# Ordering of the reused `y_b` buffers (residual plus second FFN bias) on the vector engine in the FFN phase

A Trainium2 kernel in raw Bass, reviewed for correctness before it was run.

## The reference

~~~python
import numpy as np
import jax
import jax.numpy as jnp
def _softmax(x, axis=-1):
    return jax.nn.softmax(x, axis=axis)
def _gelu(x):
    return jax.nn.gelu(x, approximate=True)
def _silu(x):
    return jax.nn.silu(x)
def _sigmoid(x):
    return jax.nn.sigmoid(x)
def _layernorm(x, axis=-1, eps=1e-05):
    m = jnp.mean(x, axis=axis, keepdims=True)
    v = jnp.var(x, axis=axis, keepdims=True)
    return (x - m) / jnp.sqrt(v + eps)
def _scatter_add(tgt, idx, src, axis=0):
    return tgt.at[idx].add(src)
def _segment_sum(src, seg, n):
    return jax.ops.segment_sum(src, seg, n)
kernel_name = 'mk_metaformer_d1_conv_nhwc768_r4_41262d'
def setup_inputs(seed: int=0):
    np.random.seed(seed)
    _w = jnp.asarray
    def _rec_inputs():
        import jax
        import jax.numpy as jnp
        _gk = jax.random.key(seed)
        x = -0.0005963 + 1.001 * jax.random.normal(jax.random.fold_in(_gk, 1), (4, 32, 32, 192), jnp.float32)
        return x
    x = _rec_inputs()
    def _L0_conv_setup():
        import jax, jax.numpy as jnp
        import numpy as np
        B, H, W, C = (4, 32, 32, 192)
        NH = 12
        HD = C // NH
        def _get_rel_pos(q_size, k_size, rel_pos):
            q_coords = jnp.arange(q_size)[:, None] * max(k_size / q_size, 1.0)
            k_coords = jnp.arange(k_size)[None, :] * max(q_size / k_size, 1.0)
            rel = (q_coords - k_coords + (k_size - 1) * max(q_size / k_size, 1.0)).astype(jnp.int32)
            return rel_pos[rel]
        key = jax.random.key(seed)
        ks = jax.random.split(key, 12)
        s = 1.0 / np.sqrt(C)
        return {'hidden_states': jax.random.normal(ks[0], (B, H, W, C), jnp.float32), 'Wq': jax.random.normal(ks[1], (C, C), jnp.float32) * s, 'bq': jax.random.normal(ks[2], (C,), jnp.float32) * 0.02, 'Wk': jax.random.normal(ks[3], (C, C), jnp.float32) * s, 'bk': jax.random.normal(ks[4], (C,), jnp.float32) * 0.02, 'Wv': jax.random.normal(ks[5], (C, C), jnp.float32) * s, 'bv': jax.random.normal(ks[6], (C,), jnp.float32) * 0.02, 'Wp': jax.random.normal(ks[7], (C, C), jnp.float32) * s, 'bp': jax.random.normal(ks[8], (C,), jnp.float32) * 0.02, 'rel_h': jax.random.normal(ks[9], (2 * H - 1, HD), jnp.float32) * 0.02, 'rel_w': jax.random.normal(ks[10], (2 * W - 1, HD), jnp.float32) * 0.02}
    _L0_conv_all = _L0_conv_setup()
    _L0_conv_in = {k: v for k, v in _L0_conv_all.items() if k in ('Wq', 'bq', 'Wk', 'bk', 'Wv', 'bv', 'Wp', 'bp', 'rel_h', 'rel_w')}
    del _L0_conv_all
    def _L0_ffn_setup():
        import jax, jax.numpy as jnp
        import numpy as np
        QN, QP = (-8, 7)
        def round_pass(x):
            return x + jax.lax.stop_gradient(jnp.round(x) - x)
        def _quant_act(x, alpha_a):
            a = alpha_a.mean()
            return round_pass(jnp.clip(x / a, QN, QP))
        def _quant_w(w, alpha_w):
            return round_pass(jnp.clip(w / alpha_w[:, None], QN, QP))
        key = jax.random.key(seed)
        ks = jax.random.split(key, 9)
        B, S, D, H = (16, 256, 192, 768)
        def unif(k, shape):
            return jax.random.uniform(k, shape, jnp.float32, 0.02, 0.1)
        return {'x0': jax.random.normal(ks[0], (B, S, D), jnp.float32), 'w1': jax.random.normal(ks[1], (H, D), jnp.float32) * 0.02, 'b1': jax.random.normal(ks[2], (H,), jnp.float32) * 0.02, 'alpha_w1': unif(ks[3], (H,)), 'alpha_a1': unif(ks[4], (D,)), 'w2': jax.random.normal(ks[5], (D, H), jnp.float32) * 0.02, 'b2': jax.random.normal(ks[6], (D,), jnp.float32) * 0.02, 'alpha_w2': unif(ks[7], (D,)), 'alpha_a2': unif(ks[8], (H,))}
    _L0_ffn_all = _L0_ffn_setup()
    _L0_ffn_in = {k: v for k, v in _L0_ffn_all.items() if k in ('w1', 'b1', 'alpha_w1', 'alpha_a1', 'w2', 'b2', 'alpha_w2', 'alpha_a2')}
    del _L0_ffn_all
    return {'x': x, 'L0_conv_Wq': _L0_conv_in['Wq'], 'L0_conv_bq': _L0_conv_in['bq'], 'L0_conv_Wk': _L0_conv_in['Wk'], 'L0_conv_bk': _L0_conv_in['bk'], 'L0_conv_Wv': _L0_conv_in['Wv'], 'L0_conv_bv': _L0_conv_in['bv'], 'L0_conv_Wp': _L0_conv_in['Wp'], 'L0_conv_bp': _L0_conv_in['bp'], 'L0_conv_rel_h': _L0_conv_in['rel_h'], 'L0_conv_rel_w': _L0_conv_in['rel_w'], 'L0_ffn_w1': _L0_ffn_in['w1'], 'L0_ffn_b1': _L0_ffn_in['b1'], 'L0_ffn_alpha_w1': _L0_ffn_in['alpha_w1'], 'L0_ffn_alpha_a1': _L0_ffn_in['alpha_a1'], 'L0_ffn_w2': _L0_ffn_in['w2'], 'L0_ffn_b2': _L0_ffn_in['b2'], 'L0_ffn_alpha_w2': _L0_ffn_in['alpha_w2'], 'L0_ffn_alpha_a2': _L0_ffn_in['alpha_a2']}
def reference(x, L0_conv_Wq, L0_conv_bq, L0_conv_Wk, L0_conv_bk, L0_conv_Wv, L0_conv_bv, L0_conv_Wp, L0_conv_bp, L0_conv_rel_h, L0_conv_rel_w, L0_ffn_w1, L0_ffn_b1, L0_ffn_alpha_w1, L0_ffn_alpha_a1, L0_ffn_w2, L0_ffn_b2, L0_ffn_alpha_w2, L0_ffn_alpha_a2):
    import jax
    import jax.numpy as jnp
    def _L0_conv_ref(hidden_states, Wq, bq, Wk, bk, Wv, bv, Wp, bp, rel_h, rel_w):
        import jax, jax.numpy as jnp
        import numpy as np
        B, H, W, C = (4, 32, 32, 192)
        NH = 12
        HD = C // NH
        def _get_rel_pos(q_size, k_size, rel_pos):
            q_coords = jnp.arange(q_size)[:, None] * max(k_size / q_size, 1.0)
            k_coords = jnp.arange(k_size)[None, :] * max(q_size / k_size, 1.0)
            rel = (q_coords - k_coords + (k_size - 1) * max(q_size / k_size, 1.0)).astype(jnp.int32)
            return rel_pos[rel]
        b, h, w, c = hidden_states.shape
        hw = h * w
        x = hidden_states.reshape(b, hw, c)
        def heads(t):
            return t.reshape(b, hw, NH, HD).transpose(0, 2, 1, 3).reshape(b * NH, hw, HD)
        q = heads(x @ Wq + bq)
        k = heads(x @ Wk + bk)
        v = heads(x @ Wv + bv)
        attn = jnp.einsum('bqd,bkd->bqk', q, k) / np.sqrt(HD)
        Rh = _get_rel_pos(h, h, rel_h)
        Rw = _get_rel_pos(w, w, rel_w)
        rq = q.reshape(b * NH, h, w, HD)
        rel_bias_h = jnp.einsum('bhwc,hkc->bhwk', rq, Rh)
        rel_bias_w = jnp.einsum('bhwc,wkc->bhwk', rq, Rw)
        attn = (attn.reshape(b * NH, h, w, h, w) + rel_bias_h[:, :, :, :, None] + rel_bias_w[:, :, :, None, :]).reshape(b * NH, hw, hw)
        attn = jax.nn.softmax(attn, axis=-1)
        out = jnp.einsum('bqk,bkd->bqd', attn, v)
        out = out.reshape(b, NH, h, w, HD).transpose(0, 2, 3, 1, 4).reshape(b, h, w, c)
        return out @ Wp + bp
    def _L0_ffn_ref(x0, w1, b1, alpha_w1, alpha_a1, w2, b2, alpha_w2, alpha_a2):
        import jax, jax.numpy as jnp
        import numpy as np
        QN, QP = (-8, 7)
        def round_pass(x):
            return x + jax.lax.stop_gradient(jnp.round(x) - x)
        def _quant_act(x, alpha_a):
            a = alpha_a.mean()
            return round_pass(jnp.clip(x / a, QN, QP))
        def _quant_w(w, alpha_w):
            return round_pass(jnp.clip(w / alpha_w[:, None], QN, QP))
        xq = _quant_act(x0, alpha_a1)
        wq1 = _quant_w(w1, alpha_w1)
        x1 = jnp.einsum('bsd,hd->bsh', xq, wq1)
        x1 = x1 * alpha_w1 * alpha_a1.mean() + b1
        x1 = jax.nn.gelu(x1, approximate=False)
        x1 = jnp.clip(x1, -10.0, 10.0)
        hq = _quant_act(x1, alpha_a2)
        wq2 = _quant_w(w2, alpha_w2)
        x2 = jnp.einsum('bsh,dh->bsd', hq, wq2)
        x2 = x2 * alpha_w2 * alpha_a2.mean() + b2
        return x2
    def _gn(v, G=32, eps=1e-05):
        B_, H_, W_, C_ = v.shape
        g = v.reshape(B_, H_, W_, G, C_ // G)
        m = jnp.mean(g, axis=(1, 2, 4), keepdims=True)
        s = jnp.var(g, axis=(1, 2, 4), keepdims=True)
        return ((g - m) / jnp.sqrt(s + eps)).reshape(v.shape)
    def _ln_c(v, eps=1e-06):
        m = jnp.mean(v, axis=-1, keepdims=True)
        s = jnp.var(v, axis=-1, keepdims=True)
        return (v - m) / jnp.sqrt(s + eps)
    def _ln_t(v, eps=1e-05):
        m = jnp.mean(v, axis=-1, keepdims=True)
        s = jnp.var(v, axis=-1, keepdims=True)
        return (v - m) / jnp.sqrt(s + eps)
    def _to_tokens(v):
        B_, H_, W_, C_ = v.shape
        return v.reshape(B_, H_ * W_, C_)
    def _from_tokens(t, like):
        return t.reshape(like.shape)
    x = x + _L0_conv_ref(_ln_c(x), L0_conv_Wq, L0_conv_bq, L0_conv_Wk, L0_conv_bk, L0_conv_Wv, L0_conv_bv, L0_conv_Wp, L0_conv_bp, L0_conv_rel_h, L0_conv_rel_w)
    t = _to_tokens(x)
    t = t + _L0_ffn_ref(_ln_t(t), L0_ffn_w1, L0_ffn_b1, L0_ffn_alpha_w1, L0_ffn_alpha_a1, L0_ffn_w2, L0_ffn_b2, L0_ffn_alpha_w2, L0_ffn_alpha_a2)
    x = _from_tokens(t, x)
    return x
_drawn_inputs = setup_inputs
def setup_inputs(seed=0):
    import zlib
    import numpy as np
    out = dict(_drawn_inputs(seed))
    spreads = {}
    factors = {'L0_conv_bq': 23.13,
     'L0_conv_bk': 200.0,
     'L0_conv_rel_h': 8.0,
     'L0_conv_rel_w': 8.0,
     'L0_ffn_b1': 44.136,
     'L0_ffn_alpha_w1': 21.672,
     'L0_ffn_b2': 2.737,
     'L0_ffn_alpha_w2': 22.84,
     'L0_ffn_alpha_a2': 200.0,
     'L0_conv_bp': 2.695,
     'L0_ffn_w1': 8.0,
     'L0_ffn_w2': 8.0}
    for name, (base, spread) in spreads.items():
        noise = np.random.default_rng([zlib.crc32(name.encode()), seed]).standard_normal(out[name].shape)
        drawn = base * np.exp(spread * noise) if base else spread * noise
        out[name] = jnp.asarray(drawn.astype(out[name].dtype))
    for name, factor in factors.items():
        out[name] = (out[name] * factor).astype(out[name].dtype)
    return out
~~~

## The kernel before

This version failed with a data race:

~~~text
RaceCondition: Single-core race (core 0)
WRITE(ff_y_b0) without proper synchronization with prior op READ(ff_y_b0) which is DVE instruction #1349, but this WRITE is only synchronized with DVE instructions through #1348.
Prior Instruction I-11775 : DVE TensorTensor wait:S[ff_yb_done]>=1 out=[dt.float32@ff_res0_set:[[768, 128], [1, 768]]] in=[dt.float32@ff_ffn0_set:[[768, 128], [1, 768]], dt.float32@ff_y_b0_set:[[768, 128], [1, 768]]] op=AluOpType.add  update:S[ff_res_done]++1
Current Instruction I-11777 : DVE TensorTensor wait:S[ff_y_done]>=3 out=[dt.float32@ff_y_b0_set:[[768, 128], [1, 768]]] in=[dt.float32@ff_y0_set:[[768, 128], [1, 768]], dt.float32@op_mix_q0_set+4608:[[10240, 128], [0, 4], [1, 192]]] op=AluOpType.add  update:S[ff_yb_done]++1
~~~

Parts that the change does not touch are left out, as marked.

~~~python
from contextlib import ExitStack
import concourse.bass as bass
from concourse import mybir
F32 = mybir.dt.float32
F16 = mybir.dt.float16
BF16 = mybir.dt.bfloat16
ALU = mybir.AluOpType
ACT = mybir.ActivationFunctionType
AX_X = mybir.AxisListType.X
P = 128
BATCH, GRID, C = 4, 32, 192
SEQ = GRID * GRID
TOKENS = BATCH * SEQ
NH = 12
HD = C // NH
QUAD = 4
NQUAD = NH // QUAD
QC = QUAD * HD
UNITS = BATCH * NQUAD
REL = 2 * GRID - 1
HALF = C // 2
GROUP = 512
TILES = GROUP // P
GROUPS = TOKENS // GROUP
HID = 768
HT = HID // P
KT = SEQ // P
SLOT = 32
PER = 8
CHUNKS = GRID // PER
BLK = GRID // 2
MAGIC = 1.5 * 2.0 ** 23
QN, QP = -8.0, 7.0
# ... lines 34 to 43 left out
FIRST, LAST = Group(0, 0), Group(GROUPS // 2 - 1, 1)
# ... lines 45 to 47 left out
class Phase:
# ... lines 49 to 55 left out
    def sb(self, name, shape, dt):
        return self.stack.enter_context(self.nc.sbuf_tensor(f"{self.name}_{name}", shape, dt))
    def ps(self, name, shape, dt):
        return self.stack.enter_context(self.nc.psum_tensor(f"{self.name}_{name}", shape, dt))
    def sem(self, name):
        return self.stack.enter_context(self.nc.semaphore(f"{self.name}_{name}"))
# ... lines 62 to 73 left out
class Operands(Keep):
    VARIANTS = 5
    TILE_ORDER = (2, 3, 4, 5, 6, 7, 0, 1)
    VARIANT_OF = (3, 4, 0, 0, 1, 1, 2, 2)
    SEGMENTS = ((3, 0, P), (4, P, P), (0, 2 * P, 2 * P), (1, 4 * P, 2 * P), (2, 6 * P, 2 * P))
    A_AT, MAX_ROW, B_AT = 4 * HD, 4 * HD + 2 * BLK, 4 * HD + 2 * BLK + 2
    N_LOADS = 4 + 4 + 1 + 2 * (4 + 5)
    N_HOT = 5
# ... lines 82 to 159 left out
    def load_bias(self, sp, u, i):
        ROW, COL = 0, 1
# ... lines 162 to 173 left out
class FfnInputs(Keep):
    N_PARAMS = 3 + NH
# ... lines 176 to 256 left out
def phase_project(nc, x, wq, bq, wk, bk, wv, bv, tables, ops, prepare, qk_dram, v_dram):
    with Phase(nc, "pr") as ph:
# ... lines 259 to 287 left out
        COL_TABLE_AT = ((1, 2), (GROUPS - 2, 1), (GROUPS - 1, 1), (GROUPS - 1, 2))
# ... lines 289 to 450 left out
def phase_rel_bias(nc, tables, bias_dram, ops, prepare):
    RING = 3
    TURN_AFTER = 4
# ... lines 454 to 557 left out
def phase_attention(nc, ops, ffn_in, out_dram):
    STEPS = 2 * KT
    LAG = 2
    PRING = 4
    PIECES = QUAD * KT * 2
    PER_STEP = PIECES // STEPS
    LEAD = 3
    RING = 3
    with Phase(nc, "at") as ph:
        mix_q, mix_k, v_u, ident, ident16, sum_pick = ops.mix_q, ops.mix_k, ops.v_u, ops.ident, ops.ident16, ops.sum_pick
        MAX_ROW, TILE_ORDER = ops.MAX_ROW, ops.TILE_ORDER
# ... lines 569 to 596 left out
        BEFORE_FIRST = Unit(-1, -1, -1)
# ... lines 598 to 603 left out
        JOIN_AT, TURN_AT = {}, {}
# ... lines 605 to 608 left out
        O_AT = (LAG - 1, KT + LAG - 1)
        SUMS_AT = (O_AT[0] + 1, O_AT[1] + 1)
        SPREAD_AT = (SUMS_AT[0] + 1, SUMS_AT[1] + 1)
        BEFORE, AFTER = (0, 1, 1, 2, 2), 3
# ... lines 613 to 919 left out
            places.append(area[:, 0:n])
            area = area[:, n:]
        self.w1_f = places[0].rearrange("p (t c) -> p t c", c=C)
        self.aa2_row, self.aa1_row, self.aw1_sb, self.inv_w1 = places[1:5]
        self.w2_f = ops.spare[0:HALF, 0:2 * HID].rearrange("p (h c) -> p h c", h=2)
        wide1, wide2 = (v[:, :, :, :].bitcast(BF16).rearrange("p k h e -> p (k h e)") for v in ops.v_u[1:])
        self.w1_q = wide1[:, 0:HT * C].rearrange("p (t c) -> p t c", c=C)
        self.w2_q = wide2[0:HALF, 0:2 * HID].rearrange("p (h c) -> p h c", h=2)
    def __call__(self, ph):
        self.ident = ph.sb("ident", [P, P], BF16)
        self.w_ps = ph.ps("w_ps", [P, 2, 2 * GROUP], BF16)
        return self
    def pool(self, pool):
        make_identity(pool, self.ident, self.zeroed, self.ident_made)
    def load(self, sp):
        w1, aw1, aa1, w2, aw2, aw2_cols, aa2 = self.dram
        for dst, src in ((self.w1_f[:, :, :], w1.rearrange("(t p) c -> p t c", p=P)), (self.w2_f[:, :, :], w2.rearrange("(h p) c -> p h c", h=2)),
                         (self.aw1_sb[:, :], aw1), (self.aw2_sb[:, :], aw2_cols), (self.s2_row[:, :], aw2.partition_broadcast(P)),
                         (self.aa1_row[:, :], aa1.partition_broadcast(P)), (self.aa2_row[:, :], aa2.partition_broadcast(P))):
            sp.dma_start(dst, src).then_inc(self.params_in, 16)
    def chain(self, dve, ins):
        ins.then_inc(self.chained, 1)
        self.links += 1
        dve.wait_ge(self.chained, self.links)
    def scales(self, dve):
        step, link = self.step, lambda ins: self.chain(dve, ins)
        dve.wait_ge(self.params_in, 16 * 7)
        link(dve.reciprocal(self.inv_w1[:, :], self.aw1_sb[:, :]))
        link(dve.reciprocal(self.inv_w2[:, :], self.aw2_sb[:, :]))
        link(dve.tensor_reduce(step[:, 0:1], self.aa1_row[:, :], AX_X, ALU.add))
        link(dve.tensor_reduce(step[:, 1:2], self.aa2_row[:, :], AX_X, ALU.add))
        link(dve.tensor_scalar(step[:, 2:3], step[:, 0:1], 1.0 / C, None, ALU.mult))
        link(dve.tensor_scalar(step[:, 3:4], step[:, 1:2], 1.0 / HID, None, ALU.mult))
        link(dve.reciprocal(step[:, 4:6], step[:, 2:4]))
        link(dve.tensor_scalar(self.s1[:, :], self.aw1_sb[:, :], step[:, 2:3], None, ALU.mult))
        link(dve.tensor_scalar(self.s2_row[:, :], self.s2_row[:, :], step[:, 3:4], None, ALU.mult))
        for at, edge, limit, op in ((0, 10.0, QP, ALU.min), (1, -10.0, QN, ALU.max)):
            link(dve.tensor_scalar(self.bound[:, at:at + 1], self.inv_a2, edge, MAGIC, ALU.mult, ALU.add))
            link(dve.tensor_scalar(self.bound[:, 2 + at:3 + at], self.bound[:, at:at + 1], MAGIC + limit, None, op))
    def quantise(self, dve, which):
        raw, out, inv = ((self.w1_f, self.w1_q, self.inv_w1), (self.w2_f, self.w2_q, self.inv_w2))[which]
        for i in range(raw.shape[1]):
            last = dve.tensor_scalar(raw[:, i, :], raw[:, i, :], inv[:, i:i + 1], MAGIC, ALU.mult, ALU.add)
        self.chain(dve, last)
        self.chain(dve, dve.tensor_scalar(raw, raw, MAGIC + QP, MAGIC + QN, ALU.min, ALU.max))
        dve.tensor_scalar(out, raw, -MAGIC, None, ALU.add).then_inc(self.quantised, 1)
    def turn(self, pe, which):
        pe.wait_ge(self.quantised, which + 1)
        if which == 0:
            pe.wait_ge(self.ident_made, 1)
            for h in range(2):
                for t in range(HT):
                    last = pe.transpose(self.w_ps[0:HALF, h, t * P:(t + 1) * P], self.w1_q[:, t, h * HALF:(h + 1) * HALF], self.ident[:, :])
        else:
            pe.wait_ge(self.copied, 1)
            for t in range(HT):
                for h in range(2):
                    last = pe.transpose(self.w_ps[:, t // 3, t % 3 * 256 + h * HALF:t % 3 * 256 + (h + 1) * HALF],
                                        self.w2_q[:, h, t * P:(t + 1) * P], self.ident[0:HALF, 0:HALF])
        last.then_inc(self.turned, 1)
    def finish(self, dve, which):
        dve.wait_ge(self.turned, which + 1)
        if which == 0:
            dve.tensor_copy(self.w1_t[:, :, :], self.w_ps[0:HALF, :, 0:HID]).then_inc(self.copied, 1)
        else:
            for i in range(2):
                dve.tensor_copy(self.w2_t[:, 3 * i:3 * i + 3, :],
                                self.w_ps[:, i, 0:HID].rearrange("p (t c) -> p t c", c=256)[:, :, 0:C])
def phase_ffn(nc, ffn_in, wt, out):
    with Phase(nc, "ff") as ph:
        wp_sb, b2_row, b1_sb, x_in, att = ffn_in.wp_sb, ffn_in.b2_row, ffn_in.b1_sb, ffn_in.x_in, ffn_in.att
        params_in, x_loaded, att_loaded, N_PARAMS = ffn_in.params_in, ffn_in.x_loaded, ffn_in.att_loaded, ffn_in.N_PARAMS
        ident = ph.sb("ident", [P, P], BF16)
        magic = ph.sb("magic", [P, 1], F32)
        half_neg = ph.sb("half_neg", [P, TILES], F32)
        eps = ph.sb("eps", [P, TILES], F32)
        y = [ph.sb(f"y{s}", [P, TILES, C], F32) for s in range(2)]
        y_b = [ph.sb(f"y_b{s}", [P, TILES, C], F32) for s in range(2)]
        stats = [ph.sb(f"stats{s}", [P, TILES, 6], F32) for s in range(2)]
        meanvar = [ph.sb(f"meanvar{s}", [P, TILES, 2], F32) for s in range(2)]
        var_eps = [ph.sb(f"var_eps{s}", [P, TILES], F32) for s in range(2)]
        rstd = [ph.sb(f"rstd{s}", [P, 3, TILES], F32) for s in range(2)]
        y_n = ph.sb("y_n", [P, TILES, C], F32)
        y_r = ph.sb("y_r", [P, TILES, C], F32)
        y_q = [ph.sb(f"y_q{s}", [P, TILES, C], BF16) for s in range(2)]
        y_t = [ph.sb(f"y_t{s}", [HALF, 2, GROUP], BF16) for s in range(2)]
        y_i = ph.sb("y_i", [P, TILES, C], BF16)
        lowest = ph.sb("lowest", [P, 1], F32)
        hid = ph.sb("hid", [P, HT, GROUP], F32)
        hid_i = ph.sb("hid_i", [P, HT, GROUP], BF16)
        hid_r = ph.sb("hid_r", [P, HT, GROUP], F32)
        hid_q = [ph.sb(f"hid_q{s}", [P, HT, GROUP], BF16) for s in range(2)]
        ffn = [ph.sb(f"ffn{s}", [P, TILES, C], F32) for s in range(2)]
        res = [ph.sb(f"res{s}", [P, TILES, C], F32) for s in range(2)]
        p_ps = ph.ps("p_ps", [P, TILES, 256], F32)
        t_ps = ph.ps("t_ps", [P, 2, GROUP], BF16)
        h_ps = [ph.ps(f"h_ps{i}", [P, GROUP], F32) for i in range(3)]
        f_ps = ph.ps("f_ps", [P, TILES, 256], F32)
        zeroed, ident_made, pool_consts, magic_made = (ph.sem(n) for n in ("zeroed", "ident_made", "pool_consts", "magic_made"))
        lowest_made = ph.sem("lowest_made")
        stored = [ph.sem(f"stored{s}") for s in range(2)]
        proj_done, y_done, yb_done, stats_done, aggr_done, eps_done, pow_done, newton = (
            ph.sem(n) for n in ("proj_done", "y_done", "yb_done", "stats_done", "aggr_done", "eps_done", "pow_done", "newton"))
        yn_done, yr_done, yi_done, yq_done, t_done, yt_ready = (
            ph.sem(n) for n in ("yn_done", "yr_done", "yi_done", "yq_done", "t_done", "yt_ready"))
        h_done, gelu_done, round_done, bound_done, hq_done = (
            ph.sem(n) for n in ("h_done", "gelu_done", "round_done", "bound_done", "hq_done"))
        f_done, scaled, res_done = (ph.sem(n) for n in ("f_done", "scaled", "res_done"))
        block = ph.block()
        out_v = out.rearrange("(n t p) c -> n p t c", t=TILES, p=P)
        half_h = HT // 2
        @block.sync
        def _(sp):
            def store(g):
                sp.wait_ge(res_done, g.n + 1)
                sp.dma_start(out_v[bass.ds(g.n, 1), :, :, :].rearrange("n p t c -> (n p) t c"), res[g.s][:, :, :]).then_inc(stored[g.s], 16)
            def emit(g):
                if not (g.last or g.after(1).last):
                    sp.wait_ge(y_done, g.n + 1)
                    ffn_in.load(sp, g.after(2))
                if not (g.first or g.after(-1).first):
                    store(g.after(-2))
            each_group(sp, emit)
            store(LAST.after(-1))
            store(LAST)
            for s in range(2):
                sp.wait_ge(stored[s], 16 * (GROUPS // 2))
        @block.gpsimd
        def _(pool):
            make_identity(pool, ident, zeroed, ident_made)
            pool.memset(eps[:, :], 1e-5).then_inc(pool_consts, 1)
            pool.memset(half_neg[:, :], -0.5).then_inc(pool_consts, 1)
            pool.wait_ge(pool_consts, 2)
            pool.wait_ge(params_in, 16 * N_PARAMS)
            def inverse_std(g):
                pool.wait_ge(aggr_done, g.n + 1)
                pool.tensor_tensor(out=var_eps[g.s][:, :], in0=meanvar[g.s][:, :, 1], in1=eps[:, :], op=ALU.add).then_inc(eps_done, 1)
                pool.wait_ge(eps_done, g.n + 1)
                pool.tensor_tensor(out=rstd[g.s][:, 0, :], in0=var_eps[g.s][:, :], in1=half_neg[:, :], op=ALU.pow).then_inc(pow_done, 1)
            inverse_std(FIRST)
            inverse_std(FIRST.after(1))
            def emit(g):
                if not (g.last or g.after(1).last):
                    inverse_std(g.after(2))
            each_group(pool, emit)
        @block.vector
        def _(dve):
            def residual(g):
                st, mv, rs = stats[g.s], meanvar[g.s], rstd[g.s]
                dve.wait_ge(x_loaded[g.s], (g.it + 1) * 16)
                dve.wait_ge(proj_done, g.n + 1)
                dve.tensor_tensor(y[g.s][:, :, :], p_ps[:, :, 0:C], x_in[g.s][:, :, :], ALU.add).then_inc(y_done, 1)
                dve.wait_ge(y_done, g.n + 1)
                for t in range(TILES):
                    last = dve.bn_stats(st[:, t, :], y[g.s][:, t, :])
                last.then_inc(stats_done, 1)
                dve.wait_ge(stats_done, g.n + 1)
                dve.memset(rs[:, 1, :], 0.0)
                for t in range(TILES):
                    last = dve.bn_aggr(mv[:, t, :], st[:, t, :])
                last.then_inc(aggr_done, 1)
            def normalise(g):
                mv, rs = meanvar[g.s], rstd[g.s]
                dve.wait_ge(pow_done, g.n + 1)
                r0, r1, r2 = (rs[:, i, :] for i in range(3))
                dve.tensor_tensor(r1, r0, r0, ALU.mult).then_inc(newton, 1)
                dve.wait_ge(newton, g.n * 3 + 1)
                dve.scalar_tensor_tensor(out=r2, in0=r1, scalar=-0.5, in1=var_eps[g.s][:, :], op0=ALU.mult, op1=ALU.mult).then_inc(newton, 1)
                dve.wait_ge(newton, g.n * 3 + 2)
                dve.scalar_tensor_tensor(out=r1, in0=r2, scalar=1.5, in1=r0, op0=ALU.add, op1=ALU.mult).then_inc(newton, 1)
                dve.wait_ge(newton, g.n * 3 + 3)
                for t in range(TILES):
                    last = dve.tensor_scalar(y_n[:, t, :], y[g.s][:, t, :], mv[:, t, 0:1], rs[:, 1, t:t + 1], ALU.subtract, ALU.mult)
                last.then_inc(yn_done, 1)
                dve.wait_ge(yn_done, g.n + 1)
                dve.tensor_scalar(y_r[:, :, :], y_n[:, :, :], wt.inv_a1, MAGIC, ALU.mult, ALU.add).then_inc(yr_done, 1)
                dve.wait_ge(yr_done, g.n + 1)
                dve.tensor_scalar(y_i[:, :, :], y_r[:, :, :], MAGIC + QP, -MAGIC, ALU.min, ALU.add).then_inc(yi_done, 1)
                dve.wait_ge(yi_done, g.n + 1)
                need(dve, t_done, g.n - 1)
                dve.tensor_scalar(y_q[g.s][:, :, :], y_i[:, :, :], QN, None, ALU.max).then_inc(yq_done, 1)
            def stage_b(g, hf):
                part = slice(hf * half_h, (hf + 1) * half_h)
                dve.wait_ge(round_done, g.n * 2 + hf + 1)
                dve.tensor_scalar(hid_i[:, part, :], hid_r[:, part, :], wt.bound[:, 2:3], -MAGIC, ALU.min, ALU.add).then_inc(bound_done, 1)
                dve.wait_ge(bound_done, g.n * 2 + hf + 1)
                if hf == 0:
                    need(dve, f_done, g.n - 1)
                dve.tensor_scalar(hid_q[g.s][:, part, :], hid_i[:, part, :], lowest[:, 0:1], None, ALU.max).then_inc(hq_done, 1)
            def stage_c(g):
                dve.wait_ge(f_done, g.n + 1)
                for t in range(TILES):
                    last = dve.tensor_tensor(ffn[g.s][:, t, :], f_ps[:, t, 0:C], wt.s2_row[:, :], ALU.mult)
                last.then_inc(scaled, 1)
                dve.wait_ge(scaled, g.n + 1)
                dve.wait_ge(yb_done, g.n + 1)
                need(dve, stored[g.s], g.it * 16)
                dve.tensor_tensor(res[g.s][:, :, :], ffn[g.s][:, :, :], y_b[g.s][:, :, :], ALU.add).then_inc(res_done, 1)
            def add_b2(g):
                dve.wait_ge(y_done, g.n + 1)
                dve.tensor_tensor(y_b[g.s][:, :, :], y[g.s][:, :, :], b2_row[:, :].unsqueeze(1).to_broadcast([P, TILES, C]), ALU.add).then_inc(yb_done, 1)
            dve.memset(magic[:, :], MAGIC).then_inc(magic_made, 1)
            dve.tensor_scalar(lowest[:, :], wt.bound[:, 3:4], -MAGIC, None, ALU.add).then_inc(lowest_made, 1)
            dve.wait_ge(lowest_made, 1)
            residual(FIRST)
            normalise(FIRST)
            residual(FIRST.after(1))
            def emit(g):
                if not g.last:
                    normalise(g.after(1))
                stage_b(g, 0)
                if not (g.last or g.after(1).last):
                    residual(g.after(2))
                stage_b(g, 1)
                if not g.first:
                    stage_c(g.after(-1))
                else:
                    add_b2(g)
                if not g.last:
                    add_b2(g.after(1))
            each_group(dve, emit)
            stage_c(LAST)
        @block.scalar
        def _(act):
            act.wait_ge(magic_made, 1)
            act.wait_ge(params_in, 16 * N_PARAMS)
            def emit(g):
                act.wait_ge(t_done, g.n + 1)
                need(act, h_done, (g.n - 1) * HT)
                act.activation(y_t[g.s][:, :, :], t_ps[0:HALF, :, :], ACT.Copy).then_inc(yt_ready, 1)
                need(act, round_done, g.n * 2)
                for t in range(HT):
                    act.wait_ge(h_done, g.n * HT + t + 1)
                    act.activation(hid[:, t, :], h_ps[t % 3][:, :], ACT.Gelu, bias=b1_sb[:, t:t + 1], scale=wt.s1[:, t:t + 1]).then_inc(gelu_done, 1)
                need(act, bound_done, g.n * 2)
                for hf in range(2):
                    part = slice(hf * half_h, (hf + 1) * half_h)
                    act.wait_ge(gelu_done, g.n * HT + (hf + 1) * half_h)
                    act.activation(hid_r[:, part, :], hid[:, part, :], ACT.Identity, bias=magic[:, 0:1], scale=wt.inv_a2).then_inc(round_done, 1)
            each_group(act, emit)
        @block.tensor
        def _(pe):
            def project(g):
                pe.wait_ge(att_loaded[g.s], (g.it + 1) * 16)
                need(pe, y_done, g.n)
                for t in range(TILES):
                    for quad in range(NQUAD):
                        last = pe.matmul(p_ps[:, t, 0:C], att[g.s][:, quad, t * P:(t + 1) * P], wp_sb[:, quad, :],
                                         start=(quad == 0), stop=(quad == NQUAD - 1))
                last.then_inc(proj_done, 1)
            def hidden(g):
                pe.wait_ge(yq_done, g.n + 1)
                need(pe, yt_ready, g.n)
                for t in range(TILES):
                    for h in range(2):
                        last = pe.transpose(t_ps[0:HALF, h, t * P:(t + 1) * P], y_q[g.s][:, t, h * HALF:(h + 1) * HALF], ident[:, :])
                last.then_inc(t_done, 1)
                pe.wait_ge(yt_ready, g.n + 1)
                for t in range(HT):
                    need(pe, gelu_done, g.n * HT + t - 2)
                    for h in range(2):
                        last = pe.matmul(h_ps[t % 3][:, :], wt.w1_t[:, h, t * P:(t + 1) * P], y_t[g.s][:, h, :], start=(h == 0), stop=(h == 1))
                    last.then_inc(h_done, 1)
            def second(g):
                need(pe, scaled, g.n)
                pe.wait_ge(hq_done, g.n * 2 + 2)
                for t in range(TILES):
                    for k in range(HT):
                        last = pe.matmul(f_ps[:, t, 0:C], hid_q[g.s][:, k, t * P:(t + 1) * P], wt.w2_t[:, k, :], start=(k == 0), stop=(k == HT - 1))
                last.then_inc(f_done, 1)
            pe.wait_ge(ident_made, 1)
            pe.wait_ge(params_in, 16 * N_PARAMS)
            project(FIRST)
            project(FIRST.after(1))
            def emit(g):
                hidden(g)
                if not (g.last or g.after(1).last):
                    project(g.after(2))
                if not g.first:
                    second(g.after(-1))
            each_group(pe, emit)
            second(LAST)
def build(nc, a, out):
    qk_dram = nc.dram_tensor("qk_parts", (BATCH, 3, 2, P, SEQ), F16).ap()
    v_dram = nc.dram_tensor("v_rows", (BATCH, P, KT, NH * SLOT), F32).ap()
    bias_dram = nc.dram_tensor("bias_parts", (UNITS, 2, 2, P, SEQ), F16).ap()
    att_dram = nc.dram_tensor("att", (GROUPS, P, NQUAD, GROUP), F32).ap()
    with ExitStack() as kept:
        weights = Weights(nc, kept, a["w1"], a["alpha_w1"], a["alpha_a1"], a["w2"], a["alpha_w2"], a["alpha_w2_cols"], a["alpha_a2"])
        mix_q0 = kept.enter_context(nc.sbuf_tensor("op_mix_q0", [P, Operands.VARIANTS, QUAD, SEQ], F16))
        ffn_in = FfnInputs(nc, kept, mix_q0, a["x"], a["Wp"], a["bp"], a["b1"], a["b2"], att_dram)
        with ExitStack() as attending:
            ops = Operands(nc, attending, mix_q0, qk_dram, v_dram, bias_dram)
            weights.place(ops)
            with ExitStack() as relating:
                tables = RelTables(nc, relating, ops, a["rel_h"], a["rel_w"])
                phase_project(nc, a["x"], a["Wq"], a["bq"], a["Wk"], a["bk"], a["Wv"], a["bv"], tables, ops, weights, qk_dram, v_dram)
                phase_rel_bias(nc, tables, bias_dram, ops, weights)
            phase_attention(nc, ops, ffn_in, att_dram)
        phase_ffn(nc, ffn_in, weights, out)
def kernel(**inputs):
    import numpy as _np
    import concourse.bacc as _bacc
    from concourse import mybir as _mybir
    from concourse.bass_utils import run_bass_kernel_spmd as _run
    nc = _bacc.Bacc("TRN2", target_bir_lowering=False, num_devices=1)
    arrays, args = {}, {}
    for name, value in inputs.items():
        value = _np.asarray(value)
        short = name.replace("L0_conv_", "").replace("L0_ffn_", "")
        if short == "x":
            value = value.reshape(BATCH, 2, BLK, 2, BLK, C).transpose(0, 1, 3, 2, 4, 5).reshape(TOKENS, C)
        if short in ("Wq", "Wk", "bq", "bk"):
            value = value.reshape(-1, NQUAD, QUAD, HD).swapaxes(2, 3).reshape(value.shape)
        if short in ("rel_h", "rel_w"):
            value = value[::-1].T
        laid = {short: value}
        if short in ("b1", "alpha_w1"):
            laid = {short: value.reshape(HT, P).T}
        if short == "alpha_w2":
            laid["alpha_w2_cols"] = value.reshape(2, HALF).T
        for key, array in laid.items():
            array = _np.ascontiguousarray(array)
            arrays[f"in_{key}"] = array
            args[key] = nc.dram_tensor(f"in_{key}", array.shape, _mybir.dt.from_np(array.dtype), kind="ExternalInput").ap()
    out = nc.dram_tensor("out_0", (TOKENS, C), _mybir.dt.float32, kind="ExternalOutput").ap()
    build(nc, args, out)
    r = _run(nc, [arrays], core_ids=[0])
    return r.results[0]["out_0"].reshape(BATCH, 2, 2, BLK, BLK, C).transpose(0, 1, 3, 2, 4, 5).reshape(BATCH, GRID, GRID, C)
~~~

## The change

The FFN phase precomputes `y + b2` into one of two `y_b` buffers, off the critical path, so that the final residual add needs a single operand. The change makes `add_b2(g)` wait until the final add of group g-2 has finished reading the same buffer, through `need(dve, res_done, g.n - 1)`. This closes the reported write-after-read race on `ff_y_b0` and leaves the instruction order of the pipeline as it was.

~~~diff
--- before.py
+++ after.py
@@ -1116,8 +1116,9 @@
                 need(dve, stored[g.s], g.it * 16)
                 dve.tensor_tensor(res[g.s][:, :, :], ffn[g.s][:, :, :], y_b[g.s][:, :, :], ALU.add).then_inc(res_done, 1)
             def add_b2(g):
                 dve.wait_ge(y_done, g.n + 1)
+                need(dve, res_done, g.n - 1)
                 dve.tensor_tensor(y_b[g.s][:, :, :], y[g.s][:, :, :], b2_row[:, :].unsqueeze(1).to_broadcast([P, TILES, C]), ALU.add).then_inc(yb_done, 1)
             dve.memset(magic[:, :], MAGIC).then_inc(magic_made, 1)
             dve.tensor_scalar(lowest[:, :], wt.bound[:, 3:4], -MAGIC, None, ALU.add).then_inc(lowest_made, 1)
             dve.wait_ge(lowest_made, 1)
~~~

## The check

The check is the build for the chip, then a run in the instruction-level simulator with its race detector on. The run must end, and the outputs must be finite and agree with the reference within bounds. The ways it can end:

A. it passes
B. a data race: two accesses to the same memory (SBUF, PSUM or DRAM) that nothing orders, a PSUM bank conflict among them
C. a semaphore race: a wait that different increments can meet, or an increment or clear that is not ordered with a wait and can change what the wait sees
D. deadlock or hang: instructions wait on each other for ever, whether the build finds the cycle, the simulator stops, or the run times out
E. NaN or inf turns up in an output or on the way
F. wrong values: finite, but they differ from the reference by more than the check allows
G. a read of memory that was never written or still holds another tile's data, or an access out of bounds
H. the build refuses the kernel: no space, an operand or instruction that the hardware rules do not allow, or a check of the builder such as low-precision accumulation
I. the chip stops the program with an error

## The review, before the run

The listing omits `need`, `Group` and `each_group`. From their uses, `need` drops non-positive counts, `n = 2*it + s`, and `after(2)` keeps the same `s`. There are 4096/512 = 8 groups.

**The reported race on `y_b`.** `add_b2(g)` writes `y_b[g.s]`, last read by the `res` add of `stage_c(g-2)`. That add raises `res_done` to g-1, exactly the new threshold. For the reported pair, `add_b2(2)` now waits for `res_done >= 1`, which `stage_c(0)` supplies. The race is closed.

**Deadlock from the new wait.** `emit(g)` runs `stage_c(g-1)` and then `add_b2(g+1)`, which needs `res_done >= g`. The increment comes from earlier in the same queue, so no cycle arises. `add_b2(0)` and `add_b2(1)` ask for -1 and 0, as `need(dve, t_done, g.n - 1)` already does for the first group.

**Counts.** `yb_done` gets two increments in `emit(0)` and one in each of `emit(1)` to `emit(6)`, so 8. `stage_c(LAST)` waits for 8.

**`y`, steady state.** `residual(g+2)` in `emit(g)` overwrites `y[g.s]`. For g >= 1 its last reader, `add_b2(g)`, ran at the end of `emit(g-1)`. The `newton` and `yn_done` waits of `normalise(g+1)` come after that read and cover it. This is safe.

**`y`, first group: the least trusted place.** `emit(FIRST)` issues, in order:
- `normalise(1)` and `stage_b(0, 0)`
- `residual(g.after(2))`, which is group 2 and writes `y[0]`
- `stage_b(0, 1)`
- `add_b2(g)`, which is group 0 and reads `y[0]`
- `add_b2(1)`

`add_b2(0)` therefore reads `y[0]` after group 2 has replaced it. Its `dve.wait_ge(y_done, 1)` is a lower bound and `y_done` is already 3, so the wait passes.

`residual(2)` itself waited for `y_done >= 3` before `bn_stats`, so the write and the read are ordered and the detector has nothing to report. `y_b[0]` becomes y(group 2) + b2.

`stage_c(0)` then stores ffn(group 0) + y(group 2) + b2. The FFN term is right because `normalise(FIRST)` ran earlier.

Group 0 is the upper half of image 0 and group 2 the upper half of image 1. Their residuals are unrelated, with spread of at least about 1, so 512 of 4096 tokens are off by order 1. The new wait does not touch this order, and no later code restores `y[0]`.

**Other buffers checked:**
- `res`: `need(dve, stored[g.s], g.it * 16)` matches one store per use. SP issues `store(g-2)` in `emit(g)`, before `stage_c(g)` needs it. Safe.
- `ffn`: the reader `stage_c(g-2)` is covered by later DVE waits, now `res_done` too.
- `y_q` and `hid_q`: `t_done >= g-1` and `f_done >= g-1` cover group g-2.
- `y_n`, `y_r`, `y_i`, `hid_i`: each earlier read is followed by a completed DVE wait before the next write.
- `meanvar`, `var_eps`, `rstd`: ordered through `aggr_done` and `pow_done` in both directions.
- `hid` and `hid_r`: guarded by `round_done >= 2g` and `bound_done >= 2g`.
- `x_in` and `att`: reloaded only after `y_done >= g+1`.
- PSUM: 2 + 1 + 3 + 2 = 8 banks. `p_ps` is guarded by `y_done`, `t_ps` by `yt_ready`, `h_ps` by `gelu_done >= 6g+t-2` and `f_ps` by `scaled`. Accumulation groups sharing a bank run one after another, so `start` does not damage a partial sum.
- Shapes, dtypes and allocation are unchanged, and the earlier build already ran into this phase.

**Residual doubt.** An undiscovered race after group 2 could stop the run before the comparison, because the earlier run ended there. The trace above finds none.

Chances: A 5%, B 7%, C 1%, D 2%, E 1%, F 82%, G 1%, H 1%, I 0%.

Forecast: F

## The result

The version gave wrong values.

~~~text
output 0 (4, 32, 32, 192): relative error 4.966e-01 (under 2e-2 is asked for); farthest at (0, 6, 7, 84): -3.0996646881103516 for 3.1106390953063965
~~~

## The repair

A later version passed the same check. Against the failing version:

~~~diff
--- before.py
+++ after.py
@@ -1119,29 +1119,28 @@
                 dve.wait_ge(y_done, g.n + 1)
                 need(dve, res_done, g.n - 1)
                 dve.tensor_tensor(y_b[g.s][:, :, :], y[g.s][:, :, :], b2_row[:, :].unsqueeze(1).to_broadcast([P, TILES, C]), ALU.add).then_inc(yb_done, 1)
             dve.memset(magic[:, :], MAGIC).then_inc(magic_made, 1)
             dve.tensor_scalar(lowest[:, :], wt.bound[:, 3:4], -MAGIC, None, ALU.add).then_inc(lowest_made, 1)
             dve.wait_ge(lowest_made, 1)
             residual(FIRST)
             normalise(FIRST)
             residual(FIRST.after(1))
+            add_b2(FIRST)
             def emit(g):
                 if not g.last:
                     normalise(g.after(1))
                 stage_b(g, 0)
                 if not (g.last or g.after(1).last):
                     residual(g.after(2))
                 stage_b(g, 1)
                 if not g.first:
                     stage_c(g.after(-1))
-                else:
-                    add_b2(g)
                 if not g.last:
                     add_b2(g.after(1))
             each_group(dve, emit)
             stage_c(LAST)
         @block.scalar
         def _(act):
             act.wait_ge(magic_made, 1)
             act.wait_ge(params_in, 16 * N_PARAMS)
             def emit(g):
~~~

## Which parts matter

Each of these was run through the same check:

- only the part of the repair at lines 1128 to 1128 (from `def emit(g):`) of the failing version: gave wrong values, as before
- only the part of the repair at lines 1137 to 1138 (from `else:`) of the failing version: read memory that it had not written, or went out of bounds ("RuntimeError: Attempt to read data for sbuf tensor ff_y_b0 (id: 77) accessed memory that's potentially conflicting with /   - op_mix_q1 (line 57, ")

## Why

**The fault.** In `emit(FIRST)` the vector engine overwrites `y[0]` with group 2 before the only copy of group 0's residual has been taken from it. Two lines of `emit` produce this order:

- `residual(g.after(2))`, reached because group 0 is neither last nor next to last
- `add_b2(g)` in the `else:` branch, after `stage_b(g, 1)`

**Order of events.** Before the loop, `residual(FIRST)` puts group 0's sum in `y[0]`, `normalise(FIRST)` consumes it, and `residual(FIRST.after(1))` fills `y[1]`; `y_done` is 2. In `emit(FIRST)`, `residual` of group 2 uses slot 0 again, writes `y[0]` and raises `y_done` to 3. `add_b2(FIRST)` then waits for `y_done >= 1`, which passes, and computes y(group 2) + b2 into `y_b[0]`. In the next `emit`, `stage_c` of group 0 adds this to the correct `ffn[0]`.

These accesses to `y[0]` and `y_b[0]` are ordered by vector-engine waits, so the race detector had nothing to report about them. Later groups are safe: `add_b2(g.after(1))` in `emit(g)` copies group g+1 before `residual` of group g+3 replaces it in `emit(g+1)`.

**The message.** The farthest element (0, 6, 7, 84) lies in image 0, row 6, column 7. The host reordering makes it token 6·16 + 7 = 103, which is in group 0 (tokens 0 to 511). Group 2 begins at token 1024, the upper half of image 1, so the stored residual belongs to another image. Values of opposite sign near 3.1 fit that.

The size fits too. If the check takes a ratio of norms, and the output is mostly the residual, one eighth of the tokens with an independent value of the same variance gives sqrt(1/8 · 2) = 0.5. The tool printed 4.966e-01. The metric itself is not shown.

**The earlier version.** The same lines were there. That run stopped at the race between `add_b2` of group 2 and the `res` add of group 0, so the outputs were never compared. The added `need(dve, res_done, g.n - 1)` closed that race and uncovered this fault. It did not cause it, and the repair keeps it.

**The repair.** It moves one call: `add_b2(FIRST)` goes before `emit` and the `else:` branch goes away. The copy now happens while `y[0]` still holds group 0. The waits in `normalise` of group 1 complete that read before group 2's `residual` writes. `yb_done` still receives 8 increments: one before the loop and one in each of the seven `emit` calls before the last. This cures the fault at its source.

**The runs of parts show that both halves are needed.**

- With only the early call, the late `add_b2(FIRST)` still runs and overwrites the good `y_b[0]` with group 2's sum. The values stayed wrong.
- With only the `else:` branch removed, nothing writes `y_b[0]` for group 0. `add_b2` of group 1 raises `yb_done` to 1, which satisfies the wait in `stage_c` of group 0, and that add reads unwritten `ff_y_b0`. The tool named that tensor.

**Not settled.** Only one output element is printed, so no dump shows that group 0 alone was wrong. The bodies of `need`, `Group` and `each_group` are left out, and their behaviour is taken from their uses.

## On a chip

The chip should make the same mistake in group 0, and nothing in this fault would raise an error, because the overwrite of `y[0]` and the late read happen in program order and are properly waited for. This rests on the code alone; no run on a chip is shown.

## The review in hindsight

The forecast was right, and so was the cause. The deciding step was listing the calls of `emit(FIRST)` in issue order and noticing that group 2 "writes `y[0]`" before `add_b2(g)` "reads `y[0]`". The second useful step was reading `dve.wait_ge(y_done, 1)` as a lower bound that a count of 3 already meets.

The review also explained why the detector would stay quiet: `residual(2)` itself waits for `y_done >= 3`, so the accesses are ordered. That separated wrong values from a second race. Its estimate that the 512 tokens of group 0 take the residual of another image agrees with the printed element, which belongs to that group. Its check of the steady state correctly limited the fault to the first group. No real flaw appears in these steps.

## What to carry to other kernels

When a wait is added to close a write-after-read race, also check that each read still finds the generation of data it is meant for. A wait of the form "at least n" passes just as well after a later group has overwritten the buffer, and a race detector has nothing to report where that overwrite and the read are themselves ordered.
Trace the first trip of a pipelined loop separately, since its special branches may sit at another point relative to the prefetch than in the steady state. A run that stops at a race has not compared its values, so code that the fix leaves alone may still be wrong.
